# A change to a kernel

A Trainium2 kernel in raw Bass for eight cores. Each change is traced through the code before it is run; then its result is given, and at the end why.

## The inputs

From the reference program:

~~~python
kernel_name = 'mk_seq_preln_d1_jaxref_1024_2306a2'
def setup_inputs(seed: int = 0):
    np.random.seed(seed)
    _w = jnp.asarray
    def _L0_attn_setup():
        import jax, jax.numpy as jnp
        import numpy as np
        B, T, D, H = (1, 4096, 1024, 16)
        DK = D // H
        SCALE = 1.0 / float(np.sqrt(DK))
        NEG = -1000000000.0
        key = jax.random.key(seed)
        k1, k2, k3 = jax.random.split(key, 3)
        x = jax.random.normal(k1, (B, T, D), dtype=jnp.float32)
        Wqkv = jax.random.normal(k2, (3 * D, D), dtype=jnp.float32) * 0.02
        Wout = jax.random.normal(k3, (D, D), dtype=jnp.float32) * 0.02
        return {'x': x, 'Wqkv': Wqkv, 'Wout': Wout}
    _L0_attn_in = _L0_attn_setup()
    def _L0_ffn_setup():
        import jax, jax.numpy as jnp
        import numpy as np
        B, S, D = (4, 1024, 1024)
        NH, DH = (16, 64)
        FF = 4096
        NE = 8
        OUT = 1024
        def _scaled(k, shape, scale=0.02):
            return jax.random.normal(k, shape, jnp.float32) * scale
        def _layer_norm(x, g, b):
            m = x.mean(-1, keepdims=True)
            v = x.var(-1, keepdims=True)
            return (x - m) * jax.lax.rsqrt(v + 1e-05) * g + b
        def _rel_shift(x):
            b, h, q, k = x.shape
            x = jnp.pad(x, ((0, 0), (0, 0), (0, 0), (1, 0)))
            return x.reshape(b, h, k + 1, q)[:, :, 1:, :].reshape(b, h, q, k)
        ks = jax.random.split(jax.random.key(seed), 12)
        return {'x': jax.random.normal(ks[0], (B, S, D), jnp.float32), 'Wqkv': _scaled(ks[1], (D, 3 * D)), 'Wo': _scaled(ks[2], (D, D)), 'Wr': _scaled(ks[3], (D, D)), 'u_bias': _scaled(ks[4], (NH, DH)), 'v_bias': _scaled(ks[5], (NH, DH)), 'ln1_g': jnp.ones((D,), jnp.float32), 'ln1_b': jnp.zeros((D,), jnp.float32), 'Wff1': _scaled(ks[6], (D, FF)), 'bff1': jnp.zeros((FF,), jnp.float32), 'Wff2': _scaled(ks[7], (FF, D)), 'bff2': jnp.zeros((D,), jnp.float32), 'ln2_g': jnp.ones((D,), jnp.float32), 'ln2_b': jnp.zeros((D,), jnp.float32), 'Wg': _scaled(ks[8], (D, NE)), 'We1': _scaled(ks[9], (NE, D, FF)), 'be1': jnp.zeros((NE, FF), jnp.float32), 'We2': _scaled(ks[10], (NE, FF, D)), 'be2': jnp.zeros((NE, D), jnp.float32), 'ln3_g': jnp.ones((D,), jnp.float32), 'ln3_b': jnp.zeros((D,), jnp.float32), 'Wout': _scaled(ks[11], (D, OUT))}
    _L0_ffn_in = _L0_ffn_setup()
    _d = {
        "L0_attn_x": _L0_attn_in["x"],
        "L0_attn_Wqkv": _L0_attn_in["Wqkv"],
        "L0_attn_Wout": _L0_attn_in["Wout"],
        "L0_ffn_Wqkv": _L0_ffn_in["Wqkv"],
        "L0_ffn_Wo": _L0_ffn_in["Wo"],
        "L0_ffn_Wr": _L0_ffn_in["Wr"],
        "L0_ffn_u_bias": _L0_ffn_in["u_bias"],
        "L0_ffn_v_bias": _L0_ffn_in["v_bias"],
        "L0_ffn_ln1_g": _L0_ffn_in["ln1_g"],
        "L0_ffn_ln1_b": _L0_ffn_in["ln1_b"],
        "L0_ffn_Wff1": _L0_ffn_in["Wff1"],
        "L0_ffn_bff1": _L0_ffn_in["bff1"],
        "L0_ffn_Wff2": _L0_ffn_in["Wff2"],
        "L0_ffn_bff2": _L0_ffn_in["bff2"],
        "L0_ffn_ln2_g": _L0_ffn_in["ln2_g"],
        "L0_ffn_ln2_b": _L0_ffn_in["ln2_b"],
        "L0_ffn_Wg": _L0_ffn_in["Wg"],
        "L0_ffn_We1": _L0_ffn_in["We1"],
        "L0_ffn_be1": _L0_ffn_in["be1"],
        "L0_ffn_We2": _L0_ffn_in["We2"],
        "L0_ffn_be2": _L0_ffn_in["be2"],
        "L0_ffn_ln3_g": _L0_ffn_in["ln3_g"],
        "L0_ffn_ln3_b": _L0_ffn_in["ln3_b"],
        "L0_ffn_Wout": _L0_ffn_in["Wout"],
    }
    _x0 = _d["L0_attn_x"]
    _d["L0_attn_x"] = jax.random.normal(jax.random.fold_in(jax.random.key(seed), 1), (8, 2048, 1024), dtype=_x0.dtype)
    del _x0
    return _d
~~~

## The kernel

This version passes the check below. Parts that the changes do not touch are left out, as marked.

~~~python
import numpy as np
import ml_dtypes
import concourse.bass as bass
import concourse.mybir as mybir
from concourse.bass_utils import run_bass_kernel_spmd
F32 = mybir.dt.float32
BF16 = mybir.dt.bfloat16
U8 = mybir.dt.uint8
I32 = mybir.dt.int32
AF = mybir.ActivationFunctionType
ALU = mybir.AluOpType
AX = mybir.AxisListType
# ... lines 13 to 15 left out
NE = 8
EPS = 1e-5
SCALE = 0.125
NB = 15
EMIN = float(np.exp(np.float32(-10.0)))
EMAX = float(np.exp(np.float32(10.0)))
KB = 1024
BASE = 16512
def host_consts(T):
# ... lines 25 to 27 left out
    pe = np.concatenate([np.sin(sinu), np.cos(sinu)], axis=1).astype(np.float32)
    peT = np.ascontiguousarray(pe.T).astype(ml_dtypes.bfloat16)
    ident = np.eye(128, dtype=ml_dtypes.bfloat16)
    tri = np.tril(np.ones((128, 128), dtype=np.uint8), k=-1)
    down8 = np.broadcast_to(8.0 - np.arange(8, dtype=np.float32), (128, 8)).copy()
# ... lines 33 to 39 stand in the diff
    rc = np.broadcast_to(np.concatenate(f).astype(np.float32), (128, 688))
    rc = np.concatenate([rc, np.arange(128, dtype=np.float32)[:, None]], axis=1)
    um = np.concatenate([np.triu(np.ones((128, 128)), k=1), np.ones((128, 128))], axis=1)
    return np.ascontiguousarray(rc), um.astype(ml_dtypes.bfloat16)
# ... lines 44 to 49 left out
class Ctx:
    def __init__(self, T):
        self.T, self.TT, self.TC, self.NTC = T, T // 128, T // 512, T // 256
        nc = self.nc = bass.Bass("TRN2", target_bir_lowering=False)
        self.pe, self.ve, self.sc, self.gp, self.sy = (
            nc.tensor, nc.vector, nc.scalar, nc.gpsimd, nc.sync)
# ... lines 56 to 77 left out
        for nm in ("g1", "b1", "g2", "b2", "g3", "b3"):
# ... lines 79 to 84 left out
        s["bd"] = [nc.dram_tensor(f"bd{h}", [T * T], BF16, kind="Internal").ap()
                   for h in range(NH)]
        for nm, shape, dt in [("x2", [T, D], F32), ("lnx2", [T, D], F32),
                              ("h1", [T, D], F32), ("h2", [T, D], F32),
                              ("h1T", [D, T], BF16), ("h2b", [T, D], BF16),
                              ("ys", [NB * 256, D], BF16), ("gates", [T, 1], F32)]:
            s[nm] = nc.dram_tensor(nm, shape, dt, kind="Internal").ap()
        s["we"] = [[nc.dram_tensor(f"we{w}{g}", [NE * 128, 8192], BF16, kind="Internal").ap()
                    for g in range(4)] for w in range(2)]
        self.out = nc.dram_tensor("out", [T, D], F32, kind="ExternalOutput").ap()
        self.PS = nc.alloc_psum_tensor("ps", [128, 4096], F32)
# ... lines 96 to 102 stand in the diff
            ("ident", [128, 128], BF16),
            ("tri", [128, 128], U8), ("down8", [128, 8], F32),
            ("uv", [128, 16], F32), ("wg", [128, NE * 8], BF16),
# ... lines 106 to 111 stand in the diff
            ("nmra", [128, 1], F32), ("rstda", [128, 1], F32),
            ("bn12b", [128, 12], F32), ("mvb", [128, 2], F32),
# ... lines 114 to 120 left out
    def psv(self, bank, off, *dims):
        return bass.AP(self.PS, bank * 512 + off, [[4096, 128]] + [list(d) for d in dims])
    def here(self, name, shape, dt):
        t = self.nc.alloc_sbuf_tensor_at(name, shape, dt, offset=self.top)
        n = int(np.prod(shape[1:])) * {F32: 4, I32: 4, BF16: 2, U8: 1}[dt]
        self.top += (n + 31) // 32 * 32
        assert self.top <= 229368, (name, self.top)
# ... lines 128 to 137 stand in the diff
        self.b, self.k = b, {"plain": 4, "gained": 5, "copied": 6}[kind]
        if before:
            self.v, self.v0 = before.v, before.v0 + before.k * b.TT
            self.s, self.s0 = before.s, before.s0 + b.TT
# ... lines 142 to 145 left out
    def done(self, i):
# ... lines 147 to 156 left out
        c, ve, v, sx = self.b.c, self.b.ve, self.v, "ab"[i % 2]
# ... lines 158 to 162 left out
    def scale(self, i, src=None, out=None, g=None, bias=None):
        c, ve, v, sx = self.b.c, self.b.ve, self.v, "ab"[i % 2]
# ... lines 165 to 175 left out
    def cast(self, i, out_bf, src):
        self.b.ve.wait_ge(self.v, self.f32(i))
        self.b.ve.tensor_copy(out_bf, src).then_inc(self.v, 1)
def transposes(pe, psb, src, ident):
    for c in range(8):
        last = pe.matmul(psb[:, c * 128:(c + 1) * 128], src[:, c * 128:(c + 1) * 128],
# ... lines 182 to 190 left out
        b.top = b.arena
# ... lines 192 to 197 left out
        for nm in ("ident", "tri", "down8", "uv", "bff1c"):
# ... lines 199 to 207 left out
    def pool(self):
        b = self.b
        b.gp.dma_start(out=b.c["wg"][:, :],
                       in_=bass.AP(b.i["fWg"].tensor, 0, [[8, 128], [1024, 8], [1, 8]])
                       ).then_inc(self.wg, 16)
# ... lines 213 to 217 left out
class Qkv:
    UNITS = 24
    def __init__(self, b, name, off, before=None):
        self.b = b
        b.top = off
# ... lines 223 to 233 left out
    def pool_weights(self, src, pace=None):
# ... lines 235 to 242 left out
    def pe_unit(self, tc, k):
        b, pe = self.b, self.b.pe
        U = self.u0 + tc * self.UNITS + k
# ... lines 246 to 250 left out
        for dc in range(8):
# ... lines 252 to 254 left out
            else:
                tt, half = 4 * tc + (k - 16) // 2, k % 2
# ... lines 257 to 259 left out
            mm = pe.matmul(b.ps[U % 4], w, x, start=(dc == 0), stop=(dc == 7))
        mm.then_inc(self.mm, 1)
    def place(self, tc, k):
# ... lines 263 to 265 left out
        tt, half = 4 * tc + (k - 16) // 2, k % 2
        return blocks(self.VA, tt * 1040 + half * 8 * 65, [65, 8], [1, 64])
    def act_unit(self, tc, k):
        U = self.u0 + tc * self.UNITS + k
# ... lines 270 to 272 left out
    def dve_unit(self, tc, k):
        U = self.u0 + tc * self.UNITS + k
# ... lines 275 to 279 left out
    def over(self, eng):
        n = self.u0 + self.b.TC * self.UNITS
        eng.wait_ge(self.mm, n)
        eng.wait_ge(self.on_act, n // 2)
        eng.wait_ge(self.on_dve, n // 2)
        eng.wait_ge(self.ones, 2 if self.u0 else 1)
# ... lines 286 to 290 left out
        self.W = b.here("aWqkvT", [128, 8 * 3 * D], BF16)
# ... lines 292 to 297 left out
    def pool(self):
        self.pool_weights(self.b.i["aWqkvT"], lambda j: self.x_landed(self.b.gp, j + 1))
# ... lines 300 to 303 left out
        for tt in range(b.TT):
# ... lines 305 to 310 left out
        for tt in range(4):
# ... lines 312 to 327 left out
        for tt in range(4):
# ... lines 329 to 349 left out
        for tt in range(1, 4):
# ... lines 351 to 365 left out
        ve = self.b.ve
# ... lines 367 to 379 left out
        self.W = b.here("fqkv", [128, 8 * 3 * D], BF16)
    def pool(self):
        self.prev.prev.over(self.b.gp)
        self.pool_weights(self.b.i["fWqkv"])
# ... lines 384 to 399 left out
class Attention:
    CHUNKS, RING = 8, 3
    def __init__(self, b, name, prev, q, off, before=None, bd=None):
        self.b, self.prev, self.bd = b, prev, bd
        self.QT, self.KT, self.VA = q.QT, q.KT, q.VA
        b.top = off
        self.P = [b.here(f"{name}P{s}", [128, b.TT * 1024], BF16) for s in range(2)]
# ... lines 407 to 453 left out
    def bank_free(self, eng, use):
# ... lines 455 to 457 left out
        kind, i = self.uses[r - 2]
# ... lines 459 to 464 left out
    def fill_total(self, f):
        F = self.fills()
        return sum(16 * (2 if F[i][1] < F[i][0] // 8 else 8) for i in range(f % self.RING, f + 1,
                                                                         self.RING))
    def sp(self):
        if not self.bd:
            return
        b, T = self.b, self.b.T
        self.bd.over(b.sy)
        F = self.fills()
        for f, (g, kc) in enumerate(F):
            tcc, hp = divmod(g, 8)
            if f >= self.RING:
                g0, kc0 = F[f - self.RING]
                b.sy.wait_ge(self.s_mm, 2 * (self.m0 + self.step_of[g0, 4 * kc0 + 3]) + 2)
            for h in range(2):
                src, dst = b.s["bd"][2 * hp + h].tensor, self.sh[f % self.RING][h]
# ... lines 482 to 506 left out
    def pe_scores(self, g, sc):
        b, T, pe = self.b, self.b.T, self.b.pe
# ... lines 509 to 515 left out
        for h in range(2):
# ... lines 517 to 521 left out
            mm = pe.matmul(b.ps[2 * (m % 3) + h][:, c0:512],
# ... lines 523 to 526 left out
        if self.bd:
# ... lines 528 to 530 left out
            for h in range(2):
                for j in range(c0 // 128, 4):
                    at = j * 512 + (sc % 4) * 128
                    mm = pe.matmul(b.ps[2 * (m % 3) + h][:, j * 128:(j + 1) * 128],
# ... lines 535 to 541 left out
        tt, head = 4 * tcc + j, 2 * hp + h
# ... lines 543 to 545 left out
        last = self.step_of[g, tt]
# ... lines 547 to 585 left out
        for half in range(2):
# ... lines 587 to 596 left out
        b, T = self.b, self.b.T
# ... lines 598 to 605 left out
    def dve_probabilities(self, m, g, sc):
        b, ve, P = self.b, self.b.ve, self.P[g % 2]
# ... lines 608 to 622 left out
        b, ve = self.b, self.b.ve
# ... lines 624 to 642 left out
    def over(self, eng):
        eng.wait_ge(self.t_ev, self.t0 + self.b.TT)
class Project:
    def __init__(self, b, name, prev, ctxT, res, gains, off, before=None):
        self.b, self.name, self.prev, self.ctxT = b, name, prev, ctxT
        self.res, self.gains, self.n0 = res, gains, b.TT if before else 0
        b.top = off
# ... lines 650 to 660 left out
        self.w_ld = b.sem("o_w_ld")
# ... lines 662 to 666 left out
        b.gp.dma_start(out=blocks(self.W, 0, [D, 8], [1, D]),
                       in_=bass.AP(src.tensor, 0, [[D, 128], [128 * D, 8], [1, D]])
                       ).then_inc(self.w_ld, 16)
# ... lines 670 to 683 left out
        for it in range(b.TT + 2):
# ... lines 685 to 693 left out
    def pe_project(self, tt):
# ... lines 695 to 697 left out
        for half in range(2):
            for dc in range(8):
                mm = pe.matmul(b.ps[(n % 2) * 2 + half],
# ... lines 701 to 705 left out
        b, ve = self.b, self.b.ve
        self.prev.over(ve)
        for it in range(b.TT + 2):
# ... lines 709 to 725 left out
        b.top = w_at
        self.W = b.here("o1W", [128, 8 * D], BF16)
        b.top = lnx2_at
# ... lines 729 to 731 left out
    def pool(self):
        self.prev.prev.over(self.b.gp)
        self.pool_weights(self.b.i["aWoutT"])
# ... lines 735 to 737 left out
        for tt in range(3):
            self.sp_load(tt)
        for tt in range(b.TT):
# ... lines 741 to 750 left out
        for tt in range(b.TT):
# ... lines 752 to 776 left out
    def over(self, eng):
        TT = self.b.TT
        eng.wait_ge(self.t_ev, TT)
        for j in range(3):
            eng.wait_ge(self.sm_st[j], 16 * len(range(j, TT, 3)))
        for j in range(2):
            eng.wait_ge(self.lf_st[j], 16 * len(range(j, TT, 2)))
# ... lines 784 to 789 left out
        b.top = w_at
        self.W = b.here("o2W", [128, 8 * D], BF16)
# ... lines 792 to 794 left out
    def pool(self):
        self.prev.over(self.b.gp)
        self.pool_weights(self.b.i["fWo"])
# ... lines 798 to 802 left out
        for tt in range(3):
            self.sp_load(tt)
        for tt in range(b.TT):
# ... lines 806 to 811 left out
        for tt in range(b.TT - 2, b.TT):
# ... lines 813 to 823 left out
        for tt in range(b.TT):
# ... lines 825 to 836 left out
        ve, n = self.b.ve, self.n0 + tt
# ... lines 838 to 848 left out
    def over(self, eng):
        TT = self.b.TT
        eng.wait_ge(self.t_ev, self.n0 + TT)
        for j in range(3):
            eng.wait_ge(self.hT_st[j], 16 * len(range(j, TT, 3)))
        for j in range(2):
            eng.wait_ge(self.lf_st[j], 16 * len(range(j, self.n0 + TT, 2)))
class Relative:
    RING = 3
    def __init__(self, b, prev, consts, w_at, off):
        self.b, self.prev, self.consts = b, prev, consts
        b.top = w_at
        self.Wr = b.here("Wr", [128, 8 * D], BF16)
        pe0 = b.here("s_pe0", [128, 8 * 512], BF16)
        b.top = off
# ... lines 864 to 866 left out
        after = b.top
        b.top = at
        self.qv = [b.here(f"qv{j}", [128, b.T], BF16) for j in range(2)]
        b.top = after
        self.bst = [[b.here(f"bst{h}{j}", [128, b.T], BF16) for j in range(self.RING)]
                    for h in range(2)]
        self.w_ld = b.sem("rl_w_ld")
# ... lines 874 to 888 left out
    def pool(self):
        b = self.b
        self.prev.prev.over(b.gp)
        b.gp.dma_start(out=blocks(self.Wr, 0, [D, 8], [1, D]),
                       in_=bass.AP(b.i["fWr"].tensor, 0, [[D, 128], [128 * D, 8], [1, D]])
                       ).then_inc(self.w_ld, 16)
# ... lines 895 to 917 left out
    def pe(self):
        b, T, TC, pe = self.b, self.b.T, self.b.TC, self.b.pe
        self.prev.over(pe)
        pe.wait_ge(self.w_ld, 16)
        for i in range(8 * TC):
# ... lines 923 to 927 left out
            for dc in range(8):
                mm = pe.matmul(b.ps[i % 4],
# ... lines 930 to 935 left out
        for n, (u, p) in enumerate(self.pairs):
# ... lines 937 to 943 left out
            for lo in range(c0 // 512 * 512, c1, 512):
                a = max(c0, lo)
                for h in range(2):
                    r0, bank = 64 * h, 4 * h + 2 * (n % 2) + (lo - c0 // 512 * 512) // 512
                    mm = pe.matmul(b.ps[bank][:, a - lo:512],
# ... lines 949 to 958 left out
    def act(self):
# ... lines 960 to 966 left out
        for n, (u, p) in enumerate(self.pairs):
# ... lines 968 to 970 left out
            dst, src = self.scores(n, 0)
            b.sc.activation(dst, src, AF.Copy).then_inc(self.b_act, 1)
    def dve(self):
        b, ve = self.b, self.b.ve
# ... lines 975 to 982 left out
        for n, (u, p) in enumerate(self.pairs):
# ... lines 984 to 987 left out
            if p == 0 and u >= self.RING:
                ve.wait_ge(self.b_st[1][u % self.RING], 16 * (u // self.RING))
            dst, src = self.scores(n, 1)
            ve.tensor_copy(dst, src).then_inc(self.b_dve, 1)
    def dve_queries(self, hp):
# ... lines 993 to 995 left out
        b.ve.tensor_scalar(self.qv[hp % 2][:, :], self.prev.QT[:, hp * b.T: (hp + 1) * b.T],
                           b.c["uv"][:, 8 + hp: 9 + hp], None, ALU.add, ALU.bypass
                           ).then_inc(self.qv_ok, 1)
    def over(self, eng):
        for h in range(2):
# ... lines 1001 to 1029 stand in the diff
    def __init__(self, b, prev, consts, off):
        self.b, self.prev, self.consts = b, prev, consts
        b.top = off
        self.hid_at = b.top
        self.hid = b.here("hidT", [128, 32 * 256], BF16)
        self.hw = [b.here(f"hw{j}", [128, 8 * 256], BF16) for j in range(2)]
        self.moe_at = b.top
        b.top += 15 * KB
        self.ring_at = b.top
        self.ring = [b.here(f"W{j}", [128, 8192], BF16) for j in range(self.RING)]
        self.sel = b.here("sel", [NE, 16 * 128], BF16)
        self.be2 = b.here("be2b", [NE, D], BF16)
        b.top = self.moe_at + 15 * KB + 16 * KB
# ... lines 1043 to 1048 left out
        self.rc = b.here("rcs", [128, 689], F32)
        self.um = b.here("ums", [128, 256], BF16)
        assert b.top <= self.moe_at + 15 * KB + 48 * KB
        self.w_ld = [b.sem(f"f_w_ld{j}") for j in range(self.RING)]
# ... lines 1053 to 1055 left out
        self.up_mm, self.relu, self.dn_mm, self.dn_ev = (
            b.sem("f_up_mm"), b.sem("f_relu"), b.sem("f_dn_mm"), b.sem("f_dn_ev"))
# ... lines 1058 to 1061 left out
        self.gv, self.gexp, self.gate_st = b.sem("f_gate"), b.sem("f_gexp"), b.sem("f_gate_st")
        self.be_ld = b.sem("f_be_ld")
        self.ln = Ln(b, "copied", prev.ln)
    def slot(self, L):
        return (L + 3) % self.RING
# ... lines 1067 to 1073 stand in the diff
        b.gp.dma_start(out=self.weights(L)[:, :],
                       in_=bass.AP(src, (L % 4) * 128 * 8192, [[8192, 128], [1, 8192]])
                       ).then_inc(self.w_ld[self.slot(L)], 16)
    def pool_first(self):
        for L in range(6):
            self.b.gp.wait_ge(self.prev.p_ev, self.prev.n0 + 1 + 2 * L)
            self.load(L)
    def pool(self):
        b = self.b
        self.prev.over(b.gp)
        for L in range(6, 8):
            self.load(L)
        b.gp.dma_start(out=self.be2[:, :], in_=b.i["be2"]).then_inc(self.be_ld, 16)
    def sp(self):
# ... lines 1088 to 1091 left out
        for t, nm in ((self.g, "g2"), (self.bias, "b2"), (self.bf2, "bff2r")):
            b.sy.dma_start(out=t[:, :], in_=b.i[nm]).then_inc(self.g_ld, 16)
# ... lines 1094 to 1109 left out
        b.sy.dma_start(out=bass.AP(b.s["gates"].tensor, 0, [[b.TT, 128], [1, b.TT]]),
                       in_=b.c["gate"][:, :]).then_inc(self.gate_st, 16)
# ... lines 1112 to 1121 left out
        for t2 in range(2):
# ... lines 1123 to 1133 left out
        for fc in sorted(self.PIECES):
# ... lines 1135 to 1138 left out
        for fc in range(32):
# ... lines 1140 to 1147 left out
    def up(self, fc, W, hw):
        for dc in range(8):
            at = dc * 1024 + (fc % 8) * 128
            mm = self.b.pe.matmul(self.b.ps[fc % 2][:, 0:256], W[:, at: at + 128],
                                  hw[:, dc * 256: dc * 256 + 256],
                                  start=(dc == 0), stop=(dc == 7))
        return mm
    def down(self, fc, i, W, first=0):
        t2, dh = divmod(i, 2)
        at = (fc % 8) * 1024 + dh * 512
        return self.b.pe.matmul(
            self.b.ps[4 + i][:, :], self.hid[:, fc * 256 + t2 * 128: fc * 256 + t2 * 128 + 128],
            W[:, at: at + 512], start=(fc == first), stop=(fc == 31))
    def pe_down(self, u):
        pe = self.b.pe
        pe.wait_ge(self.relu, u * 32 + 32)
        for i in range(4):
            if u:
                pe.wait_ge(self.dn_ev, (u - 1) * 4 + i + 1)
            for fc in range(32):
                if u == 0 and i == 0 and fc % 8 == 0:
                    self.loaded(pe, 4 + fc // 8)
                mm = self.down(fc, i, self.weights(4 + fc // 8))
            mm.then_inc(self.dn_mm, 1)
    def pe_piece(self, u, fc):
        b, pe = self.b, self.b.pe
        kind, t2 = self.PIECES[fc]
# ... lines 1175 to 1180 left out
        else:
# ... lines 1182 to 1184 left out
            for dc in range(8):
                mm = pe.matmul(b.ps[3][:, 0:8], self.ht[t2][:, dc * 128:(dc + 1) * 128],
# ... lines 1187 to 1214 left out
        b, ve = self.b, self.b.ve
# ... lines 1216 to 1227 left out
        b, ve = self.b, self.b.ve
        u, t2 = divmod(ti, 2)
# ... lines 1230 to 1241 left out
        ve = self.b.ve
        u, t2 = divmod(ti, 2)
# ... lines 1244 to 1252 left out
        ve = self.b.ve
# ... lines 1254 to 1258 left out
        b, ve, v, c = self.b, self.b.ve, self.gv, self.b.c
# ... lines 1260 to 1265 left out
        ve.reduce_max(gm, lg, axis=AX.X).then_inc(v, 1)
# ... lines 1267 to 1273 left out
        ve.reduce_max(gm, ge, axis=AX.X).then_inc(v, 1)
# ... lines 1275 to 1277 left out
    def over(self, eng):
        NTC = self.b.NTC
        eng.wait_ge(self.gv, 7 * self.b.TT)
        eng.wait_ge(self.dn_mm, 4 * NTC)
        eng.wait_ge(self.relu, 32 * NTC)
        for j in range(2):
            eng.wait_ge(self.h2_st[j], 16 * NTC)
            eng.wait_ge(self.hb_st[j], 16 * NTC)
class Route:
    THR8, TRI8, THR16, JC, I128, I32, TI, P = 0, 64, 128, 384, 512, 640, 672, 688
    def __init__(self, b, dense):
        self.b, self.dense = b, dense
        b.top = dense.hid_at
# ... lines 1291 to 1294 left out
        self.t128 = [b.here(f"rt128{j}", [128, 128], F32) for j in range(3)]
# ... lines 1296 to 1304 stand in the diff
        b, pe, oh, um = self.b, self.b.pe, self.b.c["oh"], self.dense.um
        self.dense.over(pe)
        pe.wait_ge(self.dense.rc_ld, 32)
        for ti in range(16):
            mm = pe.matmul(b.ps[1][:, 0:8], um[:, 128:256], oh[:, ti * 8: ti * 8 + 8],
                           start=(ti == 0), stop=(ti == 15))
        mm.then_inc(self.mm, 1)
        pe.matmul(b.ps[0][:, 0:128], um[:, 0:128], oh[:, 0:128], start=True, stop=False)
        for s in range(1, 16):
            mm = pe.matmul(b.ps[0][:, s * 8:128], um[:, 128:256], oh[:, 0:128 - s * 8],
                           start=False, stop=(s == 15))
        mm.then_inc(self.mm, 1)
        pe.wait_ge(self.v, 37)
        for ti in range(16):
            mm = pe.matmul(b.ps[2][:, 0:64], self.Q[:, ti * 128: ti * 128 + 128],
                           self.K[:, ti * 64: ti * 64 + 64], start=(ti == 0), stop=(ti == 15))
        mm.then_inc(self.mm, 1)
    def dve(self):
        b, ve, v, c, rc = self.b, self.b.ve, self.v, self.b.c, self.dense.rc
# ... lines 1324 to 1350 left out
        ve.tensor_scalar(c["idxw"][:, :], self.ix[:, :], rc[:, self.P:self.P + 1], None, ALU.add,
                         ALU.bypass).then_inc(v, 1)
# ... lines 1353 to 1373 left out
        ve.scalar_tensor_tensor(self.q[:, :], self.kr[:, :], -128.0, self.rsel[:, :], ALU.mult,
                                ALU.add).then_inc(v, 1)
        ve.wait_ge(v, 17)
        ve.scalar_tensor_tensor(c["slot"][:, :], self.k[:, :], 128.0, self.q[:, :], ALU.mult,
                                ALU.add).then_inc(v, 1)
        ve.tensor_tensor(view(self.koh, 0, [32, 16], [1, 32]), view(self.k, 0, [1, 16], [0, 32]),
                         view(rc, self.I32, [0, 16], [1, 32]), ALU.is_equal).then_inc(v, 1)
        ve.wait_ge(v, 19)
        ve.tensor_scalar(view(self.K, 0, [64, 16], [1, 32]), view(self.koh, 0, [32, 16], [1, 32]),
                         rc[:, self.P:self.P + 1], None, ALU.mult, ALU.bypass).then_inc(v, 1)
        ve.tensor_tensor(view(self.K, 32, [64, 16], [1, 32]),
                         view(self.koh, 0, [32, 16], [1, 32]),
                         view(rc, self.TI, [1, 16], [0, 32]), ALU.mult).then_inc(v, 1)
        for ti in range(16):
            ve.tensor_scalar(self.Q[:, ti * 128: ti * 128 + 128], rc[:, self.I128:self.I128 + 128],
                             self.q[:, ti: ti + 1], None, ALU.is_equal, ALU.bypass).then_inc(v, 1)
        ve.wait_ge(self.mm, 3)
        ve.tensor_copy(self.t64[0][:, :], b.ps[2][:, 0:64]).then_inc(v, 1)
        ve.wait_ge(v, 38)
        ve.scalar_tensor_tensor(c["inv"][:, :], self.t64[0][:, 32:64], 128.0,
# ... lines 1394 to 1402 stand in the diff
                         ).then_inc(v, 1)
# ... lines 1404 to 1410 stand in the diff
        b.top = dense.moe_at
# ... lines 1412 to 1439 stand in the diff
        for t2 in range(2):
# ... lines 1441 to 1469 stand in the diff
            self.pe_up(j)
            if j + 1 < NB:
# ... lines 1472 to 1476 left out
        for t2 in range(2):
# ... lines 1478 to 1481 left out
    def pe_up(self, j):
        d, pe = self.d, self.b.pe
# ... lines 1484 to 1494 stand in the diff
        pe.wait_ge(d.dn_ev, 4 * u)
        if j == 0:
            pe.wait_ge(d.be_ld, 16)
        for i in range(4):
# ... lines 1499 to 1510 stand in the diff
        b, d, sc = self.b, self.d, self.b.sc
        self.route.over(sc)
        for j in range(NB):
            u = b.NTC + j
            sc.wait_ge(self.be_ld[j % 2], 16 * (j // 2 + 1))
            for fc in range(32):
                sc.wait_ge(d.up_mm, u * 32 + fc + 1)
                if fc == 0:
                    sc.wait_ge(d.dn_mm, u * 4)
# ... lines 1520 to 1527 left out
    def dve_transposed(self, j):
        b, d, ve = self.b, self.d, self.b.ve
        for t2 in range(2):
            ve.wait_ge(d.t_mm, b.TT + 2 * j + t2 + 1)
            if j >= 2:
                ve.wait_ge(d.up_mm, (b.NTC + j - 2) * 32 + 32)
            ve.tensor_copy(blocks(d.hw[j % 2], t2 * 128, [256, 8], [1, 128]),
                           b.psb[2 + t2][:, 0:1024]).then_inc(d.t_ev, 1)
# ... lines 1536 to 1542 stand in the diff
            n = 2 * j + t2
# ... lines 1544 to 1550 stand in the diff
        for j in range(NB):
            u = b.NTC + j
            for t2 in range(2):
                n = 2 * j + t2
                b.sy.wait_ge(d.dn_ev, 4 * u + 2 * t2 + 2)
                b.sy.dma_start(out=rows(b.s["ys"], n * 128, D), in_=self.yb[n % 3][:, :]
                               ).then_inc(self.y_st[n % 3], 16)
    def over(self, eng):
        u = self.b.NTC + NB
        eng.wait_ge(self.d.dn_mm, 4 * u)
        eng.wait_ge(self.d.dn_ev, 4 * u)
# ... lines 1562 to 1572 stand in the diff
        self.hr = [b.here(f"h2r{j}", [128, D], F32) for j in range(3)]
        self.hb = [b.here(f"h3b{j}", [128, D], BF16) for j in range(3)]
        self.ht = [b.here(f"h3ts{j}", [128, D], BF16) for j in range(3)]
        self.xr = [b.here(f"x2r{j}", [128, D], F32) for j in range(3)]
        self.ot = [b.here(f"ou{j}", [128, D], F32) for j in range(3)]
# ... lines 1578 to 1580 left out
        self.w_ld, self.g_ld = b.sem("w_w_ld"), b.sem("w_g_ld")
# ... lines 1582 to 1585 left out
        self.t_mm, self.t_ev = b.sem("w_t_mm"), b.sem("w_t_ev")
        self.o_mm, self.o_ev = b.sem("w_o_mm"), b.sem("w_o_ev")
# ... lines 1588 to 1594 stand in the diff
        b.gp.dma_start(out=self.g[:, :], in_=b.i["g3"]).then_inc(self.g_ld, 16)
        b.gp.dma_start(out=self.bias[:, :], in_=b.i["b3"]).then_inc(self.g_ld, 16)
        self.prev.over(b.gp)
        for tt in range(b.TT):
            if tt >= 3:
                b.gp.wait_ge(self.added, tt - 2)
            b.gather(self.yg[tt % 3][:, :], b.s["ys"], b.c["slot"][:, tt:tt + 1], NB * 256
                     ).then_inc(self.yg_ld[tt % 3], 16)
    def sp(self):
        b = self.b
        self.prev.over(b.sy)
        for tt in range(3):
            self.sp_load(tt)
        for tt in range(b.TT):
            if tt + 3 < b.TT:
                self.sp_load(tt + 3)
            b.sy.wait_ge(self.o_ev, tt + 1)
# ... lines 1612 to 1615 left out
    def sp_load(self, tt):
# ... lines 1617 to 1621 left out
        if tt >= 3:
            b.sy.wait_ge(self.o_ev, tt - 2)
        b.sy.dma_start(out=self.xr[tt % 3][:, :], in_=rows(b.s["x2"], tt * 128, D)
                       ).then_inc(self.xr_ld[tt % 3], 16)
    def pe(self):
        b, pe = self.b, self.b.pe
        self.prev.over(pe)
        pe.wait_ge(self.w_ld, 16)
        for it in range(b.TT + 1):
# ... lines 1631 to 1636 left out
            if it:
                self.pe_project(it - 1)
# ... lines 1639 to 1649 stand in the diff
        mm.then_inc(self.o_mm, 1)
    def act(self):
        b, sc = self.b, self.b.sc
        self.prev.over(sc)
        for it in range(b.TT + 1):
# ... lines 1655 to 1668 left out
                              ).then_inc(self.hb_ok, 1)
    def dve(self):
# ... lines 1671 to 1677 stand in the diff
                ve.wait_ge(self.yg_ld[it % 3], 16 * (it // 3 + 1))
                ve.tensor_tensor(hr[:, :], hr[:, :], self.yg[it % 3][:, :], ALU.add
# ... lines 1680 to 1687 stand in the diff
                self.ln.scale(it, hr, self.lf[it % 2][:, :], self.g[:, :], self.bias[:, :])
    def dve_out(self, tt):
        b, ve = self.b, self.b.ve
        ve.wait_ge(self.xr_ld[tt % 3], 16 * (tt // 3 + 1))
# ... lines 1692 to 1698 stand in the diff
                 "final"):
        st[name].pe()
def act_program(st):
    for name in ("qkv1", "att1", "out1", "qkv2", "rel", "att2", "out2", "dense", "moe", "final"):
# ... lines 1703 to 1707 left out
def pool_program(st):
    gp, cast = st["cast"].b.gp, st["cast"]
# ... lines 1710 to 1712 left out
    cast.pool(10, 1)
    st["out1"].pool()
    cast.pool(34, 2)
    st["qkv2"].pool()
# ... lines 1717 to 1723 stand in the diff
    cast.pool(cast.rest(), 1)
    st["moe"].pool()
# ... lines 1726 to 1757 left out
    if T not in _CACHE:
        _CACHE[T] = build_program(T)
    return _CACHE[T]
def make_inputs(full, T):
    peT, ident, tri, down8 = host_consts(T)
    rc, um = route_consts()
# ... lines 1764 to 1775 left out
    shared = dict(
# ... lines 1777 to 1780 left out
        fWe1=ups(full["L0_ffn_We1"]), fWe2=downs(full["L0_ffn_We2"]), fWout=full["L0_ffn_Wout"],
# ... lines 1782 to 1798 left out
    B, T, _ = x.shape
# ... lines 1800 to 1804 left out
~~~

## The check

Each version is built for the chip and then run in the instruction-level simulator with its race detector on. The run must end, and the outputs must be finite and agree with the reference within bounds. A version can fail by a data race, a semaphore race, a deadlock, NaN or inf, wrong values, a read of memory that it has not written, or a refusal by the build. The simulator fills memory that was never written with NaN and refuses most reads of bytes that still belong to an earlier tile.

## Change 1, to the kernel above

~~~diff
--- before.py
+++ after.py
@@ -33,7 +33,7 @@
     return peT, ident, tri, down8
 def route_consts():
     e8, a16 = np.arange(8), np.arange(16)
-    f = [np.tile(256.0 * e8, 8),
+    f = [np.tile(np.where(e8 == 0, -1.0, 256.0 * e8), 8),
          (e8[None, :] <= e8[:, None]).reshape(-1),
          np.tile(np.where(a16 == 0, 1e9, 128.0 * a16), 16),
          np.repeat(a16, 8), np.arange(128), np.arange(32), a16]
@@ -96,7 +96,7 @@
         self.ps = [self.PS[:, j * 512:(j + 1) * 512] for j in range(8)]
         psb = self.PS.ap().bitcast(BF16)
         self.psb = [psb[:, j * 1024:(j + 1) * 1024] for j in range(8)]
-        self.last = {n: self.gp.to_reg(n - 1) for n in (NE * 128, T, NB * 256)}
+        self.last = {n: self.gp.to_reg(n - 1) for n in (NE * 128, NE * 512, T, NB * 256)}
         self.top = BASE
         c = self.c = {}
         for nm, shape, dt in [
@@ -106,6 +106,7 @@
             ("bff1c", [128, 32], F32), ("oh", [128, self.TT * 8], BF16),
             ("gate", [128, self.TT], F32), ("slot", [128, self.TT], I32),
             ("idxw", [128, 16], I32), ("inv", [128, 32], I32), ("expert", [128, 16], F32), ("ginv", [128, 32], I32),
+            ("idxs", [128, 16], I32), ("idx4", [128, 16], I32),
             ("zero", [128, 128], BF16),
             ("bn12a", [128, 12], F32), ("mva", [128, 2], F32),
             ("sda", [128, 1], F32), ("sdb", [128, 1], F32), ("epsc", [128, 1], F32),
@@ -128,10 +129,10 @@
         return t
     def sem(self, name):
         return self.nc.alloc_semaphore(name)
-    def gather(self, out, src, index, n):
+    def gather(self, out, src, index, n, offset=0):
         return self.gp.indirect_dma_start(
             out=out, out_offset=None, in_=src,
-            in_offset=bass.IndirectOffsetOnAxis(ap=index, axis=0),
+            in_offset=bass.IndirectOffsetOnAxis(ap=index, axis=0), element_offset=offset,
             bounds_check=self.last[n], oob_is_err=False)
 class Ln:
     def __init__(self, b, kind, before=None):
@@ -1001,29 +1002,33 @@
             for j in range(self.RING):
                 eng.wait_ge(self.b_st[h][j], 16 * len(range(j, self.units, self.RING)))
 class ExpertCast:
+    DIRECT = (3, 7)
     def __init__(self, b):
         self.b, self.n = b, 0
         self.done = [b.sem(f"cast{j}") for j in range(2)]
-        self.jobs = [(w, g, e, r) for e in range(NE) for w in range(2) for g in range(4)
+        self.jobs = [(g, e, r) for e in range(1, NE) for g in range(8) if g not in self.DIRECT
                      for r in range(2)]
     def pool(self, count, depth):
         b = self.b
         for n in range(self.n, self.n + count):
-            w, g, e, r = self.jobs[n]
+            g, e, r = self.jobs[n]
             if n >= depth:
                 b.gp.wait_ge(self.done[(n - depth) % 2], 16 * ((n - depth) // 2 + 1))
-            src = b.i["fWe1" if w == 0 else "fWe2"].tensor
+            src = b.i["fWe1" if g < 4 else "fWe2"].tensor
             b.gp.dma_start(
-                out=bass.AP(b.s["we"][w][g].tensor, (e * 128 + r * 64) * 8192,
+                out=bass.AP(b.s["we"][g // 4][g % 4].tensor, (e * 128 + r * 64) * 8192,
                             [[2048, 256], [1, 2048]]),
-                in_=bass.AP(src, ((g * NE + e) * 128 + r * 64) * 8192, [[2048, 256], [1, 2048]])
+                in_=bass.AP(src, (((g % 4) * NE + e) * 128 + r * 64) * 8192,
+                            [[2048, 256], [1, 2048]])
             ).then_inc(self.done[n % 2], 16)
         self.n += count
     def rest(self):
         return len(self.jobs) - self.n
-    def over(self, eng):
-        for j in range(2):
-            eng.wait_ge(self.done[j], 16 * len(self.jobs) // 2)
+    def known(self, eng, e):
+        n = len([j for j in self.jobs if j[1] <= e])
+        for k in range(2):
+            if n > k:
+                eng.wait_ge(self.done[k], 16 * len(range(k, n, 2)))
 class Dense:
     RING = 10
     PIECES = {2: ("T", 0), 6: ("G", 0), 14: ("T", 1), 19: ("G", 1)}
@@ -1067,7 +1072,7 @@
     def weights(self, L):
         return self.ring[self.slot(L)]
     def loaded(self, eng, L):
-        eng.wait_ge(self.w_ld[self.slot(L)], 16 * (L // self.RING + 1))
+        eng.wait_ge(self.w_ld[self.slot(L)], 16)
     def load(self, L):
         b = self.b
         src = b.i["fWff1" if L < 4 else "fWff2"].tensor
@@ -1296,9 +1301,9 @@
         self.t64 = [b.here(f"rt64{j}", [128, 64], F32) for j in range(2)]
         self.nb, self.ends, self.base = (
             b.here(f"rt_{nm}", [128, 8], F32) for nm in ("nb", "ends", "base"))
-        self.E, self.ix, self.rsel, self.bsel, self.kr, self.k, self.q = (
+        self.E, self.ix, self.rsel, self.bsel, self.kr, self.k, self.q, self.same, self.ixp = (
             b.here(f"rt_{nm}", [128, 16], F32)
-            for nm in ("E", "ix", "rsel", "bsel", "kr", "k", "q"))
+            for nm in ("E", "ix", "rsel", "bsel", "kr", "k", "q", "same", "ixp"))
         assert b.top <= dense.hid_at + 16 * KB
         self.mm, self.v = b.sem("rt_mm"), b.sem("rt_v")
     def pe(self):
@@ -1394,9 +1399,20 @@
                                 self.t64[0][:, 0:32], ALU.mult, ALU.add).then_inc(v, 1)
         ve.scalar_tensor_tensor(c["ginv"][:, :], self.t64[0][:, 0:32], 16.0,
                                 self.t64[0][:, 32:64], ALU.mult, ALU.add).then_inc(v, 1)
+        ve.tensor_tensor(self.same[:, 1:16], self.ix[:, 1:16], self.ix[:, 0:15], ALU.is_equal
+                         ).then_inc(v, 1)
+        ve.tensor_scalar(self.ixp[:, :], self.ix[:, :], rc[:, self.P:self.P + 1], None, ALU.add,
+                         ALU.bypass).then_inc(v, 1)
+        ve.wait_ge(v, 42)
+        ve.scalar_tensor_tensor(self.ixp[:, 1:16], self.same[:, 1:16], 1024.0,
+                                self.ixp[:, 1:16], ALU.mult, ALU.add).then_inc(v, 1)
+        ve.wait_ge(v, 43)
+        ve.tensor_copy(c["idxs"][:, :], self.ixp[:, :]).then_inc(v, 1)
+        ve.tensor_scalar(c["idx4"][:, :], self.ixp[:, :], 4.0, None, ALU.mult, ALU.bypass
+                         ).then_inc(v, 1)
         ve.tensor_scalar(c["expert"][:, :], self.E[:, :], 7.0, None, ALU.min, ALU.bypass
                          ).then_inc(v, 1)
-        ve.wait_ge(v, 41)
+        ve.wait_ge(v, 46)
         ve.tensor_scalar(view(self.dense.sel, 0, [128, 16], [1, 128]),
                          bass.AP(c["expert"], 0, [[16, NE], [1, 16], [0, 128]]),
                          rc[0:NE, self.P:self.P + 1], None, ALU.is_equal, ALU.bypass
@@ -1404,7 +1420,7 @@
     def experts_known(self, eng):
         eng.wait_ge(self.v, 9)
     def over(self, eng):
-        eng.wait_ge(self.v, 42)
+        eng.wait_ge(self.v, 47)
 class Moe:
     def __init__(self, b, dense, route, cast):
         self.b, self.d, self.route, self.cast = b, dense, route, cast
@@ -1412,28 +1428,32 @@
         self.tok = [[b.here(f"tok{j}{t}", [128, D], BF16) for t in range(2)] for j in range(2)]
         self.yb = [b.here(f"yb{j}", [128, D], BF16) for j in range(3)]
         self.be = [b.here(f"be{j}", [128, 32], F32) for j in range(2)]
+        self.gs = b.here("gs", [128, 32], F32)
         assert b.top <= dense.moe_at + 15 * KB
         self.tok_ld = [b.sem(f"m_tok_ld{j}") for j in range(2)]
         self.be_ld = [b.sem(f"m_be_ld{j}") for j in range(2)]
         self.y_st = [b.sem(f"m_y_st{j}") for j in range(3)]
-        self.gs = [b.here(f"gs{j}", [128, 2], F32) for j in range(2)]
-        assert b.top <= dense.moe_at + 15 * KB
-        self.gs_ld = [b.sem(f"m_gs_ld{j}") for j in range(2)]
+        self.gs_ld = b.sem("m_gs_ld")
     def pool(self):
-        b, gp = self.b, self.b.gp
-        self.d.over(gp)
-        gp.wait_ge(self.d.gate_st, 16)
-        self.cast.over(gp)
+        b, gp, d = self.b, self.b.gp, self.d
+        for g in range(4):
+            gp.wait_ge(d.up_mm, (b.NTC - 1) * 32 + 8 * g + 8)
+            self.pool_first(g)
+        d.over(gp)
+        gp.wait_ge(d.gate_st, 16)
         self.route.experts_known(gp)
         self.pool_bias(0)
         self.route.over(gp)
         self.pool_tokens(0)
-        for j in range(NB):
+        for g in range(4, 8):
+            self.pool_first(g)
+        for j in range(1, NB):
+            self.pool_tokens(j)
+            self.pool_bias(j)
+            if j < NE:
+                self.cast.known(gp, j)
             for g in range(8):
                 self.pool_weights(j, g)
-                if g == 3 and j + 1 < NB:
-                    self.pool_tokens(j + 1)
-                    self.pool_bias(j + 1)
     def pool_tokens(self, j):
         if j >= 2:
             self.b.gp.wait_ge(self.d.t_mm, self.b.TT + 2 * (j - 2) + 2)
@@ -1441,29 +1461,39 @@
             k = 2 * j + t2
             self.b.gather(self.tok[j % 2][t2][:, :], self.b.s["h2b"],
                           self.b.c["inv"][:, k:k + 1], self.b.T).then_inc(self.tok_ld[j % 2], 16)
-        if j >= 2:
-            self.b.gp.wait_ge(self.d.dn_ev, 4 * (self.b.NTC + j - 2) + 4)
-        for t2 in range(2):
-            k = 2 * j + t2
-            self.b.gather(self.gs[j % 2][:, t2:t2 + 1], self.b.s["gates"],
-                          self.b.c["ginv"][:, k:k + 1], self.b.T).then_inc(self.gs_ld[j % 2], 16)
+            self.b.gather(self.gs[:, k:k + 1], self.b.s["gates"], self.b.c["ginv"][:, k:k + 1],
+                          self.b.T).then_inc(self.gs_ld, 16)
     def pool_bias(self, j):
         if j >= 2:
             self.b.gp.wait_ge(self.d.relu, (self.b.NTC + j - 2) * 32 + 32)
         self.b.gather(self.be[j % 2][:, :], self.b.i["be1r"], self.b.c["idxw"][:, j:j + 1],
                       NE * 128).then_inc(self.be_ld[j % 2], 16)
+    def pool_first(self, g):
+        b, d = self.b, self.d
+        src = b.i["fWe1" if g < 4 else "fWe2"].tensor
+        b.gp.dma_start(out=d.weights(g)[:, :],
+                       in_=bass.AP(src, (g % 4) * NE * 128 * 8192, [[8192, 128], [1, 8192]])
+                       ).then_inc(d.w_ld[d.slot(g)], 16)
     def pool_weights(self, j, g):
-        d, gp = self.d, self.b.gp
-        L = 8 + 8 * j + g
-        if L >= 8 + d.RING:
-            before, g0 = divmod(L - d.RING - 8, 8)
-            u0 = self.b.NTC + before
-            if g0 < 4:
-                gp.wait_ge(d.up_mm, u0 * 32 + 8 * g0 + 8)
-            else:
-                gp.wait_ge(d.dn_mm, u0 * 4 + g0 - 4 + 1)
-        self.b.gather(d.weights(L)[:, :], self.b.s["we"][g // 4][g % 4],
-                      self.b.c["idxw"][:, j:j + 1], NE * 128).then_inc(d.w_ld[d.slot(L)], 16)
+        b, d, gp = self.b, self.d, self.b.gp
+        u = b.NTC + j - 1
+        if g < 4:
+            gp.wait_ge(d.up_mm, u * 32 + 8 * g + 8)
+        else:
+            gp.wait_ge(d.dn_mm, u * 4 + g - 4 + 1)
+        if g not in self.cast.DIRECT:
+            b.gather(d.weights(g)[:, :], b.s["we"][g // 4][g % 4], b.c["idxs"][:, j:j + 1],
+                     NE * 128).then_inc(d.w_ld[d.slot(g)], 16)
+            return
+        src = b.i["fWe1" if g < 4 else "fWe2"].tensor
+        for k in range(4):
+            b.gather(d.weights(g)[:, k * 2048:(k + 1) * 2048],
+                     bass.AP(src, 0, [[2048, NE * 512], [1, 2048]]), b.c["idx4"][:, j:j + 1],
+                     NE * 512, (g % 4) * NE * 128 * 8192 + k * 2048
+                     ).then_inc(d.w_ld[d.slot(g)], 16)
+    def loaded(self, eng, j, g):
+        n = 64 if g in self.cast.DIRECT else 16
+        eng.wait_ge(self.d.w_ld[self.d.slot(g)], 32 + n * j)
     def pe(self):
         self.pe_transposes(0)
         for j in range(NB):
@@ -1484,11 +1514,10 @@
         u = self.b.NTC + j
         pe.wait_ge(d.t_ev, self.b.TT + 2 * j + 2)
         for fc in range(32):
-            L = 8 + 8 * j + fc // 8
             if fc % 8 == 0:
-                d.loaded(pe, L)
+                self.loaded(pe, j, fc // 8)
             pe.wait_ge(d.relu, u * 32 + fc - 1)
-            d.up(fc, d.weights(L), d.hw[j % 2]).then_inc(d.up_mm, 1)
+            d.up(fc, d.weights(fc // 8), d.hw[j % 2]).then_inc(d.up_mm, 1)
     def pe_down(self, j):
         d, pe = self.d, self.b.pe
         u = self.b.NTC + j
@@ -1499,12 +1528,11 @@
             pe.matmul(self.b.ps[4 + i], d.sel[:, j * 128: j * 128 + 128],
                       d.be2[:, (i % 2) * 512: (i % 2) * 512 + 512], start=True, stop=False)
         for fc in range(32):
-            L = 8 + 8 * j + 4 + fc // 8
             if fc % 8 == 0:
-                d.loaded(pe, L)
+                self.loaded(pe, j, 4 + fc // 8)
                 pe.wait_ge(d.relu, u * 32 + fc + 8)
             for i in range(4):
-                mm = d.down(fc, i, d.weights(L), None)
+                mm = d.down(fc, i, d.weights(4 + fc // 8), None)
             if fc % 8 == 7:
                 mm.then_inc(d.dn_mm, 1)
     def act(self):
@@ -1536,7 +1564,7 @@
     def dve_out(self, j):
         b, d, ve = self.b, self.d, self.b.ve
         u = b.NTC + j
-        ve.wait_ge(self.gs_ld[j % 2], 32 * (j // 2 + 1))
+        ve.wait_ge(self.gs_ld, 32 * (j + 1))
         ve.wait_ge(d.dn_mm, 4 * u + 4)
         for i in range(4):
             t2, dh = divmod(i, 2)
@@ -1544,7 +1572,7 @@
             if n >= 3:
                 ve.wait_ge(self.y_st[n % 3], 16 * (n // 3))
             ve.tensor_scalar(self.yb[n % 3][:, dh * 512: dh * 512 + 512], b.ps[4 + i],
-                             self.gs[j % 2][:, t2:t2 + 1], None, ALU.mult, ALU.bypass
+                             self.gs[:, n:n + 1], None, ALU.mult, ALU.bypass
                              ).then_inc(d.dn_ev, 1)
     def sp(self):
         b, d = self.b, self.d
@@ -1562,11 +1590,11 @@
         for j in range(3):
             eng.wait_ge(self.y_st[j], 16 * len(range(j, 2 * NB, 3)))
 class Output:
+    BANKS = (0, 2, 6)
     def __init__(self, b, prev, dense):
         self.b, self.prev, self.d = b, prev, dense
-        free = [dense.weights(8 + 8 * NB - 10 + j) for j in range(2)]
-        self.W = free[0]
-        b.top = dense.ring_at + 16 * KB * dense.slot(8 + 8 * NB - 9)
+        self.W = dense.ring[1]
+        b.top = dense.ring_at + 16 * KB * 2
         self.g = b.here("g3s", [128, D], F32)
         self.bias = b.here("b3s", [128, D], F32)
         b.top = dense.ring_at + 16 * KB * 3
@@ -1588,7 +1616,6 @@
         self.ln = Ln(b, "gained", dense.ln)
     def pool(self):
         b = self.b
-        b.gp.wait_ge(self.d.dn_mm, 4 * (b.NTC + NB - 1))
         b.gp.dma_start(out=blocks(self.W, 0, [D, 8], [1, D]),
                        in_=bass.AP(b.i["fWout"].tensor, 0, [[D, 128], [128 * D, 8], [1, D]])
                        ).then_inc(self.w_ld, 16)
@@ -1639,11 +1666,11 @@
     def pe_project(self, tt):
         b, pe = self.b, self.b.pe
         pe.wait_ge(self.t_ev, tt + 1)
-        if tt >= 2:
-            pe.wait_ge(self.o_ev, tt - 1)
+        if tt >= 3:
+            pe.wait_ge(self.o_ev, tt - 2)
         for half in range(2):
             for dc in range(8):
-                mm = pe.matmul(b.ps[(tt % 2) * 2 + half],
+                mm = pe.matmul(b.ps[self.BANKS[tt % 3] + half],
                                self.ht[tt % 3][:, dc * 128:(dc + 1) * 128],
                                self.W[:, dc * D + half * 512: dc * D + half * 512 + 512],
                                start=(dc == 0), stop=(dc == 7))
@@ -1671,7 +1698,7 @@
         b, ve = self.b, self.b.ve
         self.prev.over(ve)
         ve.wait_ge(self.g_ld, 32)
-        for it in range(b.TT + 2):
+        for it in range(b.TT + 3):
             if it < b.TT:
                 hr = self.hr[it % 3]
                 ve.wait_ge(self.hr_ld[it % 3], 16 * (it // 3 + 1))
@@ -1680,8 +1707,8 @@
                                  ).then_inc(self.added, 1)
                 ve.wait_ge(self.added, it + 1)
                 self.ln.stats(it, hr)
-            if it >= 2:
-                self.dve_out(it - 2)
+            if it >= 3:
+                self.dve_out(it - 3)
             if it < b.TT:
                 if it >= 2:
                     ve.wait_ge(self.hb_ok, it - 1)
@@ -1692,7 +1719,7 @@
         if tt >= 3:
             ve.wait_ge(self.o_st[tt % 3], 16 * (tt // 3))
         ve.wait_ge(self.o_mm, tt + 1)
-        ve.tensor_tensor(self.ot[tt % 3][:, :], b.psv((tt % 2) * 2, 0, [1, 1024]),
+        ve.tensor_tensor(self.ot[tt % 3][:, :], b.psv(self.BANKS[tt % 3], 0, [1, 1024]),
                          self.xr[tt % 3][:, :], ALU.add).then_inc(self.o_ev, 1)
 def pe_program(st):
     for name in ("qkv1", "att1", "out1", "qkv2", "rel", "att2", "out2", "dense", "route", "moe",
@@ -1717,7 +1744,6 @@
     st["rel"].pool()
     cast.pool(14, 2)
     st["rel"].over(gp)
-    cast.pool(28, 1)
     st["out2"].pool()
     st["dense"].pool_first()
     st["dense"].pool()
~~~

### Trace

1. The diff in order.
   - `route_consts`: first threshold becomes -1.
   - `self.last`: gains NE*512. New int tiles `idxs`, `idx4`. `gather` gains an element offset.
   - `ExpertCast`: jobs drop expert 0 and g 3, 7; `over` becomes `known`.
   - `Dense.loaded`: constant 16.
   - `Route`: tiles `same`, `ixp`; five DVE operations added; v totals 42 to 47.
   - `Moe`: one `gs` [128,32], one semaphore `gs_ld`; fixed weight slots; `pool_first`, four-piece direct gathers, a new `loaded`.
   - `Output`: W in `ring[1]`, a wait removed, `BANKS` (0,2,6), DVE lag 3.
   - `pool_program`: loses `cast.pool(28, 1)`.

2. Thresholds. Does -1 break the block count? If the unseen compare is count > threshold, each expert gets max(1, ceil(c/256)) blocks. For 2048 tokens the worst sum is 8 + 7 = 15 = NB. Every expert owns a block, so block j has expert at most j and block 0 has expert 0. That is what `pool_first` and `known(gp, j)` need.

3. Route counts. The old chain ran inv 39, ginv 40, expert 41, sel 42. The new one runs inv 39, ginv 40, same 41, ixp 42, then `wait_ge(v, 42)`, ixp again 43, a wait for 43, idxs 44, idx4 45, expert 46, a wait for 46, sel 47. `over` waits for 47. Column 0 of `same` is never written, and the read is `self.same[:, 1:16]`, so it stays unread. Inputs are fp32 SBUF on VectorE, and the update of `ixp` is in place with equal patterns. The counts agree.

4. Index values. A block with the same expert gets index + 1024, beyond 1023, so the gather skips it and the slot keeps the old weights. In `idx4` the smallest skipped value is 4096, against the bound 4095. A valid row r gives 4r rows of 2048 elements, which is 8192r, plus `k * 2048` and the group offset. Four pieces make the whole 8192 columns. Addressing holds.

5. Weight slots. `slot(L) = (L+3) % 10`, so g 0..7 use slots 3..9 and 0. Dense adds 16 and `pool_first` makes 32. Block 1 adds 16, or 4*16 = 64 for g 3 and 7; `loaded` waits for 32 + n*j. At j=14 a direct group waits for 928 = 32 + 14*64. Rewrites wait for `up_mm` or `dn_mm` of block j-1: j=1, g=3 waits for 8*32 + 32 with NTC 8, and g=7 for 36, the last dn increment of block 0. `pool_first(0..3)` wait for the last dense unit; 4..7 follow `d.over`. Each slot's next load follows a PE operation that came after the earlier load's wait. These semaphores are ordered.

6. Cast. Jobs are 7*6*2 = 84; 10 + 34 + 14 = 58 leaves 26. Job 58 at depth 1 waits for done[1] at 16*29, exactly jobs 1..57 odd. `known(1)` waits for 96 on each. Could a gather meet an unfinished job? At depth 1, issuing job 83 implies 0..82 have landed; job 83 is expert 7, g 6, whose rows are read only from block 7 on, after `known(7)`. Rows read earlier have experts at most 6. Closed by actual rows.

7. Space. Moe's area: tok 4*2048, yb 3*2048, be 256, gs 128, total 14720 of 15360. Route and constants grow by 128 bytes each; their totals cannot be formed.

8. `gs_ld`. The removed code had `gs_ld[j % 2]`, and a wait for `dn_ev` of block j-2 before a pair was refilled. The new pair is `self.b.gather(self.gs[:, k:k + 1], ...).then_inc(self.gs_ld, 16)`, two per block on one semaphore. The reader is `ve.wait_ge(self.gs_ld, 32 * (j + 1))`. Columns are distinct, so nothing is overwritten. Can the wait be met by a different block's increments?
   Pool order: `pool_tokens(0)` issues columns 0 and 1; `pool_first(4..7)` has no wait; `pool_tokens(1)` at j=1 has no wait, since `if j >= 2` is false, and issues columns 2 and 3. Four gathers worth 64 can be in flight, while DVE waits for 32 in `dve_out(0)`.
   The Trainium skill's DMA page says completion is not ordered between DMAs, that engines finish independently, and that two DMAs in flight sharing one semaphore can satisfy a threshold before the first has landed. From `gs_ld` alone, 32 could come partly from columns 2 and 3.

9. Does another wait order them? At j=2 Pool waits for `t_mm` of block 0, which rests on `tok_ld[0]`, a different semaphore from different DMAs. Block 0's `dn_mm` and `relu` waits rest on weights and tokens; none reads `gs_ld`. Pool itself never waits on it. For a middle trip, `pool_tokens(8)` needs only block 6's transposes, the bias wait comes later, and the preceding `pool_weights(7, 7)` waits for `dn_mm` of block 6, which PE reaches without DVE's block 6 gate wait. So pairs 7 and 8 also overlap. The suspicion remains: seen from `gs_ld` alone, different increments can meet the wait, with the scale read of `gs[:, 0:1]` behind it.

10. Output. `ring[1]` and the offset of slot 2 equal the old slots 1 and 2 (118 gives 1, 119 gives 2). Block weights no longer use them, so the removed `dn_mm` wait protected nothing there; `rc` and `um`, which share that area, are finished by `route.over`, which Pool passed. The banks are pairs 0-1, 2-3, 6-7. Project 3 waits for `o_ev` 1, released by `dve_out(0)` at it=3. At it=3 DVE first needs hr 3, whose load precedes the `o_ev` wait unless the unseen lines of `sp_load` differ. The transposes' banks are left out, so overlap with 6-7 cannot be settled.

11. Deadlock in Moe. PE runs up(j), transposes(j+1), down(j). Tokens j+1 are issued after weights (j,7), which needs down(j-1), already issued. No cycle.

12. Weighing. The one suspicion left is `gs_ld`: if it is a fault, it is structural on every run, as thresholds of 32 per block are shared by pairs in flight. Late data would be a consequence; the semaphore race is met first. Forecast: the check reports a semaphore race on `m_gs_ld`.

Verdict before the run: it fails with a semaphore race (chance of passing: 17 in 100).

### Result

The version read memory that it had not written, or went out of bounds.

~~~text
IndexError: indirect indices [512, 516, 520, 524, 528, 532, 536, 540, 544, 548, 552, 556, 560, 564, 568, 572, 576, 580, 584, 588, 592, 596, 600, 604, 608, 612, 616, 620, 624, 628, 632, 636, 640, 644, 648, 652, 656, 660, 664, 668, 672, 676, 680, 684, 688, 692, 696, 700, 704, 708, 712, 716, 720, 724, 728, 732, 736, 740, 744, 748, 752, 756, 760, 764, 768, 772, 776, 780, 784, 788, 792, 796, 800, 804, 808, 812, 816, 820, 824, 828, 832, 836, 840, 844, 848, 852, 856, 860, 864, 868, 872, 876, 880, 884, 888, 892, 896, 900, 904, 908, 912, 916, 920, 924, 928, 932, 936, 940, 944, 948, 952, 956, 960, 964, 968, 972, 976, 980, 984, 988, 992, 996, 1000, 1004, 1008, 1012, 1016, 1020] address outside the 8388608-element indirect tensor and the bounds check lets them through
~~~

## Why change 1 failed

Another version passed the same check. Against the failing version (the hunks that bear on the fault; 3 others are left out):

~~~diff
--- before.py
+++ after.py
@@ -1483,12 +1485,12 @@
             gp.wait_ge(d.dn_mm, u * 4 + g - 4 + 1)
         if g not in self.cast.DIRECT:
             b.gather(d.weights(g)[:, :], b.s["we"][g // 4][g % 4], b.c["idxs"][:, j:j + 1],
-                     NE * 128).then_inc(d.w_ld[d.slot(g)], 16)
+                     NE * 128 - 128).then_inc(d.w_ld[d.slot(g)], 16)
             return
         src = b.i["fWe1" if g < 4 else "fWe2"].tensor
         for k in range(4):
             b.gather(d.weights(g)[:, k * 2048:(k + 1) * 2048],
-                     bass.AP(src, 0, [[2048, NE * 512], [1, 2048]]), b.c["idx4"][:, j:j + 1],
+                     bass.AP(src, 0, [[2048, 4 * NE * 512], [1, 2048]]), b.c["idx4"][:, j:j + 1],
                      NE * 512, (g % 4) * NE * 128 * 8192 + k * 2048
                      ).then_inc(d.w_ld[d.slot(g)], 16)
     def loaded(self, eng, j, g):
~~~

The cause is the direct gather's source view, `bass.AP(src, 0, [[2048, NE * 512], [1, 2048]])`: 8 * 512 = 4096 rows of 2048, which is the message's 8388608 elements.

The offset is `(g % 4) * NE * 128 * 8192 + k * 2048`. `DIRECT = (3, 7)` makes `g % 4` 3, so it starts at 3 * 8388608 = 25165824, three times the whole view. Every unskipped index therefore lands outside.

The printed indices, 512 to 1020 in steps of 4, are 4 times 128 to 255: expert 1's rows, so by program order the stop is most likely the first block of expert 1 at g = 3, k = 0. That block is j = 1 only if expert 0 fills a single block. They are below the bound 4095, so the index check lets them through. The deciding rule, that index plus offset must stay inside the declared view, comes from the message.

The repair's `4 * NE * 512` declares 33554432 elements. The last row's k = 3 piece ends at 25165824 + 4092 * 2048 + 6144 + 2048 = 33554432, an exact fit. On the printed lines the direct gather's addresses do not change, so this corrects the declaration. The lowered bound `NE * 128 - 128` in the same hunk belongs to the gather from `we`, which reads `idxs` and not the printed multiples of 4.

`We1` and `We2` hold 8 * 1024 * 4096 = 33554432 elements, and the cast and `pool_first` use the same group stride. The bytes exist, so from the code only the checker objects; a chip was not run.

The trace in hindsight. Step 4 went wrong. It closed "Addressing holds" after checking the row index against 4095 and the four pieces against 8192 columns, but never multiplied out the view `[[2048, NE * 512], [1, 2048]]`. It assumed the group offset was free to leave that view. For g = 3 the offset alone, 25165824, against 8388608 elements would have raised the question before the run.

Steps 8, 9 and 12 made `gs_ld` the fault met first, structural on every run. The run stopped on the gather instead, so the forecast that the check reports this race was wrong. The printed hunks of the repair do not touch the `gs_ld` lines, but three hunks are left out, so whether the passing version kept those lines cannot be seen.

The other recounts hold: 47 on `v`, 84 jobs, 928 at j = 14.

To carry over. When an indirect gather gains an element offset, multiply out the extent of the declared source view and compare it with the sum of the offset, the largest used index that passes the bound multiplied by the row length, and one row; the index bound alone does not cover the offset.
